# A change to a kernel

A Trainium2 kernel in raw Bass. Each change is traced through the code before it is run; then its result is given, and at the end why.

## The inputs

From the reference program:

~~~python
kernel_name = 'mk_xattn_ffn_d1_seqx_r4_f2c84f'
~~~

The reference program's inputs, by name, type and shape:

~~~text
x: float32 [1, 2048, 256]
ctx_768: float32 [1, 1601, 192]
L0_xattn_Wq: float32 [256, 1024]
L0_xattn_Wk: float32 [192, 1024]
L0_xattn_Wv: float32 [192, 1024]
L0_xattn_Wo: float32 [1024, 256]
L0_xattn_bo: float32 [256]
L0_ffn_router_w: float32 [8, 256]
L0_ffn_w1: float32 [8, 256, 1024]
L0_ffn_b1: float32 [8, 1024]
L0_ffn_w2: float32 [8, 1024, 256]
L0_ffn_b2: float32 [8, 256]
~~~

## The kernel

This version passes the check below. Parts that the changes do not touch are left out, as marked.

~~~python
from contextlib import ExitStack
import concourse.bass as bass
from concourse import mybir
ALU = mybir.AluOpType
ACT = mybir.ActivationFunctionType
AX = mybir.AxisListType
F32 = mybir.dt.float32
F32R = mybir.dt.float32r
BF16 = mybir.dt.bfloat16
I32 = mybir.dt.int32
U32 = mybir.dt.uint32
P = 128
EPS = 1e-5
def raw(ap):
    return ap.bitcast(F32)
class Shapes:
    def __init__(self, x, ctx, wq, router_w, w1):
        self.NT, self.D = x.shape[1], x.shape[2]
        self.NK, self.DC = ctx.shape[1], ctx.shape[2]
        self.DI = wq.shape[1]
        self.DH = 64
        self.H = self.DI // self.DH
        self.TT = self.NT // P
        self.KT = -(-self.NK // P)
        self.NKP = self.KT * P
        self.LAST = self.NK - (self.KT - 1) * P
        self.KD = self.D // P
        self.NP = self.H // 2
        self.QC = 512
# ... lines 30 to 38 stand in the diff
def refine_rstd(dve, var, rstd, tmp, done, count):
    dve.tensor_tensor(tmp, rstd, rstd, ALU.mult).then_inc(done, 1)
    dve.wait_ge(done, count + 1)
    dve.scalar_tensor_tensor(out=tmp, in0=var, scalar=EPS, in1=tmp, op0=ALU.add, op1=ALU.mult).then_inc(done, 1)
    dve.wait_ge(done, count + 2)
    dve.tensor_scalar(tmp, tmp, -0.5, 1.5, ALU.mult, ALU.add).then_inc(done, 1)
# ... lines 45 to 62 stand in the diff
            return ctx.enter_context(nc.sbuf_tensor(name, shape, dt))
        TT, KT, KD, LAST = S.TT, S.KT, S.KD, S.LAST
        HP = P // 2
        x_in = G.x_in
# ... lines 67 to 73 left out
        w_in = [sb(f"w_in{n}", [P, 2, S.DI]) for n in range(2)]
# ... lines 75 to 81 stand in the diff
        s_c, s_cz = sem("p_c_loaded"), sem("p_c_padded")
# ... lines 83 to 88 left out
        s_vev = [sem(f"p_v_copied{i}") for i in range(2)]
# ... lines 90 to 97 stand in the diff
        tjobs = ct + xt
        NTJ = len(tjobs)
        def targets(job):
            src, tiles, k = job
# ... lines 102 to 107 left out
        vjobs = [(kt, half) for kt in range(KT) for half in range(2)]
        LOADS = (48, 16, 48)
        NPJ = 4
        def width(n):
            return S.KC if n < NPJ else S.QC
# ... lines 113 to 122 stand in the diff
                sp.dma_start(c_in[:, 0:KT - 1, 0:S.DC],
                             A["ctx"][0, 0:(KT - 1) * P, :].rearrange("(t p) d -> p t d", p=P)).then_inc(s_c, 16)
                sp.dma_start(c_in[:, 0:KT - 1, S.DC:2 * P],
                             A["ctx"][0, 0:(KT - 1) * P, P:S.DC].rearrange("(t p) d -> p t d", p=P)).then_inc(s_c, 16)
                sp.wait_ge(s_cz, 1)
                sp.dma_start(c_in[0:LAST, KT - 1, 0:S.DC], A["ctx"][0, (KT - 1) * P:S.NK, :]).then_inc(s_c, 16)
                sp.dma_start(c_in[0:LAST, KT - 1, S.DC:2 * P],
                             A["ctx"][0, (KT - 1) * P:S.NK, P:S.DC]).then_inc(s_c, 16)
                def load_split(n, w):
                    sp.dma_start(w_in[n][:, 0, :], A[w][0:P, :]).then_inc(s_w[n], 16)
                    sp.dma_start(w_in[n][0:HP, 1, :], A[w][P:S.DC, :]).then_inc(s_w[n], 16)
                    sp.dma_start(w_in[n][HP:P, 1, :], A[w][P:S.DC, :]).then_inc(s_w[n], 16)
                load_split(0, "wk")
                for g in range(4):
                    t = slice(g * TT // 4, (g + 1) * TT // 4)
                    sp.dma_start(x_in[:, t, :], A["x"][0].rearrange("(t p) d -> p t d", p=P)[:, t, :]).then_inc(s_x[g], 16)
                sp.dma_start(w_in[1][:], A["wq"].rearrange("(k p) n -> p k n", p=P)).then_inc(s_w[1], 16)
                sp.wait_ge(s_wlo, 1)
                load_split(2, "wv")
                def store_weight(n, scr):
                    sp.wait_ge(s_whi, n + 1)
                    sp.wait_ge(s_wlo, n + 1)
                    for k in range(2):
# ... lines 146 to 172 stand in the diff
            @block.gpsimd
            def _(pool):
# ... lines 175 to 181 left out
                pool.affine_select(out=G.pad_bias[:], in_=G.pad_bias[:], compare_op=ALU.is_gt, fill=-10000.0,
# ... lines 183 to 194 stand in the diff
                    pool.tensor_tensor(w_lo[n], w_in[n][:], raw(w_hi[n]), ALU.subtract).then_inc(s_wlo, 1)
            @block.vector
            def _(dve):
                dve.memset(c_in[HP:P, KT - 1, :], 0.0).then_inc(s_cz, 1)
# ... lines 199 to 202 left out
                def lo(j):
# ... lines 204 to 227 left out
                for t in range(TT):
                    dve.tensor_scalar(x_in[:, t, :], x_in[:, t, :], mv[:, t, 0:1], rstd[:, t:t + 1],
                                      ALU.subtract, ALU.mult).then_inc(s_xn, 1)
                for j in range(len(ct), NTJ):
                    for n in proj_before(j):
                        proj_lo(n)
                    lo(j)
                weight_hi(2)
                for n in range(NPJ, 2 * NPJ):
# ... lines 237 to 244 stand in the diff
                    if kt >= VS:
                        dve.wait_ge(s_vst[kt % VS], 16 * (kt // VS))
                    dve.tensor_copy(v_slot[kt % VS][:, 512:1024], ps[4 + (2 * kt + 1) % 4][:]).then_inc(s_vev[1], 1)
                    rough(2 * kt + 1)
            @block.scalar
            def _(act):
                def hi(j):
                    hi_t, lo_t, r0, n = targets(tjobs[j])
                    act.wait_ge(s_ps, j + 1)
# ... lines 254 to 261 stand in the diff
                act.wait_ge(s_mv, TT)
# ... lines 263 to 276 left out
            def _(pe):
# ... lines 278 to 281 left out
                def proj(n):
                    if n >= NPJ:
                        pe.wait_ge(s_stlo, n - NPJ + 1)
                    if n < NPJ:
                        hi, lo, cols = w_hi[0], w_lo[0], slice(n * S.KC, (n + 1) * S.KC)
                        terms = [(hi[:, 0, 0:P], G.c1_hi[:, cols]), (hi[:, 0, 0:P], G.c1_lo[:, cols]), (lo[:, 0, 0:P], G.c1_hi[:, cols]),
                                 (hi[:, 1, 0:P], G.c2[:, cols]), (lo[:, 1, 0:P], G.c2[:, cols])]
                    else:
                        hi, lo, cols = w_hi[1], w_lo[1], slice((n - NPJ) * S.QC, (n - NPJ + 1) * S.QC)
# ... lines 291 to 317 left out
                for j, (kt, half) in enumerate(vjobs):
                    if j < 4:
                        pe.wait_ge(s_stlo, NPJ + j + 1)
                    else:
                        pe.wait_ge(s_vev[half], kt - 1)
                    keys = slice(kt * P, (kt + 1) * P)
                    cols = slice(half * 512, half * 512 + 512)
                    product(ps[4 + j % 4][:], [(c[:, keys], w[:, k, cols]) for c, w, k in (
# ... lines 326 to 346 stand in the diff
        eng.wait_ge(s, count)
# ... lines 348 to 369 stand in the diff
        den_c, rec_c = G.den_c, G.rec_c
        mx = sb("mx", [P, NMU])
# ... lines 372 to 390 stand in the diff
        scores_ready, exp_done, pv_done = sem("scores_ready"), sem("exp_done"), sem("pv_done")
        rough_ready, rough_used = G.rough_ready, G.rough_used
        max_ready, maxt_ready, mrow_ready = (sem(n) for n in ("max_ready", "maxt_ready", "mrow_ready"))
        proj_ready, stage_hi, stage_lo = sem("proj_ready"), sem("stage_hi"), sem("stage_lo")
        summed_dve, summed_pool = sem("summed_dve"), sem("summed_pool")
# ... lines 396 to 409 stand in the diff
                pe.wait_ge(mrow_ready, unit + 1)
            elif s in PROJ_SLOTS and s != PROJ_SLOTS[0]:
                pe.wait_ge(stage_lo, PROJ_JOBS * p + u * len(PROJ_SLOTS) + PROJ_SLOTS.index(s))
            elif s == MROW_SLOT and u < 2 and not last:
# ... lines 414 to 429 stand in the diff
            pe.wait_ge(max_ready, unit + 1)
# ... lines 431 to 441 stand in the diff
            is_q, c = block_of(n)
            if n == 0:
                pe.wait_ge(w_loaded, 32 * pair)
            if is_q:
                cols = slice(c * QC, (c + 1) * QC)
                terms = [(wq_s[:, 2 * part + k, :], xt[:, k, cols])
                         for part, xt in ((0, G.xt_hi), (0, G.xt_lo), (1, G.xt_hi)) for k in range(S.KD)]
            else:
                cols = slice(c * KC, (c + 1) * KC)
                terms = [(wk_s[:, 0, :], G.c1_hi[:, cols]), (wk_s[:, 0, :], G.c1_lo[:, cols]),
                         (wk_s[:, 2, :], G.c1_hi[:, cols]), (wk_s[:, 1, :], G.c2[:, cols]), (wk_s[:, 3, :], G.c2[:, cols])]
# ... lines 453 to 494 stand in the diff
            pool.wait_ge(summed_pool, (unit + 1) * NPL)
# ... lines 496 to 502 left out
        def act_o(act, unit):
            act.wait_ge(pv_done, (unit + 1) * KT)
# ... lines 505 to 510 left out
        def sp_den(sp, unit):
            sp.wait_ge(den_copied, unit + 1)
            for b in range(2):
                sp.dma_start(den_c[8 * b:8 * b + 8, :], den_sb[b * HP:b * HP + 1, :]).then_inc(den_moved, 16)
# ... lines 515 to 517 left out
        def sp_rec(sp, unit):
# ... lines 519 to 521 left out
            for b in range(2):
                sp.dma_start(rec[b * HP:(b + 1) * HP, :], G.rec_scr[b:b + 1, :].to_broadcast([HP, QC])).then_inc(rec_placed, 16)
# ... lines 524 to 537 stand in the diff
            t = tiles[k + 1]
            eng.wait_ge(exp_done, slot + t + 1)
            if k == 0:
                if dve:
                    wait_for(eng, joined, unit)
                else:
                    wait_for(eng, den_ready, unit - 1)
                other = probs[:, (u * KT + tiles[0]) % RING, :]
            else:
# ... lines 547 to 582 stand in the diff
                if s in PROJ_SLOTS and u < 2 and not last:
                    x_wait(pe, p, u, s, last)
                    pe_proj(pe, u * len(PROJ_SLOTS) + PROJ_SLOTS.index(s), p + 1)
# ... lines 586 to 597 stand in the diff
                    by_dve, n = tile_summed((g - RING) % KT)
                    then = p * UNITS + (g - RING) // KT
                    if by_dve:
# ... lines 601 to 607 stand in the diff
                    act_o(act, unit - 1)
                if s == DEN_SLOT and not (first and u == 0):
# ... lines 610 to 643 stand in the diff
            for u in range(UNITS):
                if not (first and u == 0):
                    pool_join(pool, (u - 1) % UNITS, p * UNITS + u - 1)
                for k in range(NPL):
# ... lines 648 to 684 stand in the diff
        G.last_dve_rec = lambda dve: dve_rec(dve, NP * UNITS - 1)
        G.last_sp_rec = lambda sp: sp_rec(sp, NP * UNITS - 1)
# ... lines 687 to 738 stand in the diff
                pool_pair(pool, 0, first=True)
                with pool.Fori(1, NP) as p:
                    pool_pair(pool, p)
                pool_join(pool, UNITS - 1, NP * UNITS - 1)
def phase_output(nc, S, A, G, sem, out):
    TT, D, E, NP, QC = S.TT, S.D, S.E, S.NP, S.QC
# ... lines 745 to 747 left out
    with ExitStack() as ctx:
        def sb(name, shape, dt=F32):
            return ctx.enter_context(nc.sbuf_tensor(name, shape, dt))
        wo_hi, wo_lo = G.wo_hi, G.wo_lo
# ... lines 752 to 783 left out
        with nc.Block() as block:
# ... lines 785 to 814 left out
            def _(pool):
# ... lines 816 to 819 left out
                def lo(b):
# ... lines 821 to 832 left out
            def _(act):
                def hi(b):
# ... lines 835 to 861 left out
            def _(dve):
                def lo(b):
# ... lines 864 to 954 left out
RT = 104
SEARCH_BITS = 30
def phase_experts(nc, S, A, G, sem, out):
    TT, D, E, HT, KD, CAP = S.TT, S.D, S.E, S.HT, S.KD, S.CAP
    ST = -(-CAP // RT)
    TAIL = CAP - (ST - 1) * RT
# ... lines 961 to 965 left out
    rows = [RT] * (ST - 1) + [TAIL]
    with ExitStack() as ctx:
        def sb(name, shape, dt=F32):
            return ctx.enter_context(nc.sbuf_tensor(name, shape, dt))
        def ps(name, shape):
# ... lines 971 to 975 left out
        part = sb("part", [P, 3], BF16)
# ... lines 977 to 979 left out
        before = sb("before", [P, P], BF16)
# ... lines 981 to 984 left out
        tile_no, slot = sb("tile_no", [P, E, TT]), sb("slot", [P, E, TT], BF16)
# ... lines 986 to 1088 left out
        def pe_xgt(pe, e, i, b, n):
# ... lines 1090 to 1096 left out
            bank, tiles = groups[n]
# ... lines 1098 to 1101 left out
        def act_xgt(act, e, n):
            act.wait_ge(xgt_ready, TJ * e + n + 1)
            src, hi, _ = xgt_views(n)
            act.activation(hi, src, ACT.Copy).then_inc(xgt_hi_done, 1)
        def dve_xgt(dve, e, n):
            dve.wait_ge(xgt_hi_done, TJ * e + n + 1)
            src, hi, lo = xgt_views(n)
# ... lines 1109 to 1133 left out
        def pe_y(pe, e, b, j):
# ... lines 1135 to 1138 left out
            bank = (ST * b + j) % 2
# ... lines 1140 to 1368 left out
def build(nc, A, out, debug=None):
    S = Shapes(A["x"], A["ctx"], A["wq"], A["router_w"], A["w1"])
    G = Shared()
    with ExitStack() as top:
        def sem(name):
# ... lines 1374 to 1381 stand in the diff
        G.table = nc.dram_tensor("table", [S.NT, S.D + S.E], F32).ap()
        G.ident = top.enter_context(nc.sbuf_tensor("ident", [P, P], F32))
        G.ones = top.enter_context(nc.sbuf_tensor("ones", [P, P], F32))
        G.pad_bias = top.enter_context(nc.sbuf_tensor("pad_bias", [P, 1], F32))
        G.scores = top.enter_context(nc.sbuf_tensor("scores", [P, S.E, S.TT], F32))
        G.b1_t = top.enter_context(nc.sbuf_tensor("b1_t", [P, S.E * S.HT], F32))
# ... lines 1388 to 1399 stand in the diff
                def sb(name, shape, dt=F32R):
# ... lines 1401 to 1411 stand in the diff
            if debug is None:
                phase_output(nc, S, A, G, sem, out)
        if debug is None:
            phase_experts(nc, S, A, G, sem, out)
# ... lines 1416 to 1418 left out
def kernel(**inputs):
# ... lines 1420 to 1423 left out
    arrays, A = {}, {}
    for name, short in _INS.items():
        a = _np.ascontiguousarray(inputs[name])
        arrays[f"in_{short}"] = a
        A[short] = nc.dram_tensor(f"in_{short}", a.shape, mybir.dt.from_np(a.dtype), kind="ExternalInput").ap()
# ... lines 1429 to 1432 left out
~~~

## The check

Each version is built for the chip and then run in the instruction-level simulator with its race detector on. The run must end, and the outputs must be finite and agree with the reference within bounds. A version can fail by a data race, a semaphore race, a deadlock, NaN or inf, wrong values, a read of memory that it has not written, or a refusal by the build. The simulator fills memory that was never written with NaN and refuses most reads of bytes that still belong to an earlier tile.

## Change 1, to the kernel above

~~~diff
--- before.py
+++ after.py
@@ -30,9 +30,12 @@
         self.QB = self.NT // self.QC
         self.UQ = 2 * self.QC
         self.KC = self.NKP // 4
-        self.MC = 402
-        self.MS = [0, self.MC - 2, self.NK - 2 * self.MC + 2, self.NK - self.MC]
-        assert self.MS[2] <= self.MS[1] + self.MC and self.DC == P + P // 2
+        self.MC = 512
+        self.MF = self.NK // self.MC
+        self.MT = self.NK - self.MF * self.MC
+        self.MT += self.MT % 2
+        self.QT = self.QC // P
+        assert self.QT * self.MT <= self.MC and self.DC == P + P // 2
         self.E, self.HID = router_w.shape[0], w1.shape[2]
         self.HT = self.HID // P
         self.CAP = int(self.NT * 2.0 / self.E) + 1
@@ -45,18 +48,27 @@
     dve.wait_ge(done, count + 3)
     dve.tensor_tensor(rstd, rstd, tmp, ALU.mult).then_inc(done, 1)
     dve.wait_ge(done, count + 4)
-def head_parts(S, G, hd):
-    HP = P // 2
-    q1, q2, k1, k2 = G.q1[hd], G.q2[hd], G.k1[hd], G.k2[hd]
-    return ((q1[0:HP, :], G.q_scr, 0), (q1[HP:P, :], G.q_scr, 0), (q2[0:HP, :], G.q_scr, 1),
-            (k1[0:HP, :], G.k_scr, 0), (k1[HP:P, :], G.k_scr, 1), (k2[0:HP, :], G.k_scr, 0))
-MJOBS = 32
+def rows_of(hd):
+    return slice(hd * (P // 2), (hd + 1) * (P // 2))
+MJOBS = 13
 ROUGH_LEAD = 2
-def rough_scores(S, G, pe, bank, hd, half, j):
-    q0, k0 = half * S.UQ + (j // 4) * P, S.MS[j % 4]
-    pe.matmul(bank[:, 0:S.MC], G.q1[hd][:, q0:q0 + P], G.k1[hd][:, k0:k0 + S.MC], start=True, stop=True).then_inc(G.rough_ready, 1)
-def rough_max(S, G, dve, bank, j):
-    dve.tensor_reduce(G.mx_part[:, j // 4, j % 4:j % 4 + 1], bank[:, 0:S.MC], AX.X, ALU.max).then_inc(G.rough_used, 1)
+def rough_scores(S, G, pe, bank, b, hd, c, j):
+    rows, q0 = rows_of(hd), c * S.QC
+    if j < MJOBS - 1:
+        t, k0 = q0 + (j // S.MF) * P, (j % S.MF) * S.MC
+        last = pe.matmul(bank[:, 0:S.MC], G.q_hi[b][rows, t:t + P], G.k_hi[b][rows, k0:k0 + S.MC], start=True, stop=True)
+    else:
+        for i in range(S.QT):
+            last = pe.matmul(bank[:, i * S.MT:(i + 1) * S.MT], G.q_hi[b][rows, q0 + i * P:q0 + (i + 1) * P],
+                             G.k_hi[b][rows, S.NK - S.MT:S.NK], start=True, stop=True)
+    last.then_inc(G.rough_ready[hd], 1)
+def rough_max(S, G, dve, bank, hd, j):
+    part = G.mx_part[:, hd * S.QT:(hd + 1) * S.QT, :]
+    if j < MJOBS - 1:
+        dve.tensor_reduce(part[:, j // S.MF, j % S.MF:j % S.MF + 1], bank[:, 0:S.MC], AX.X, ALU.max).then_inc(G.rough_used[hd], 1)
+    else:
+        dve.tensor_reduce(part[:, :, S.MF], bank[:, 0:S.QT * S.MT].rearrange("p (t k) -> p t k", k=S.MT), AX.X,
+                          ALU.max).then_inc(G.rough_used[hd], 1)
 def phase_prologue(nc, S, A, G, sem):
     with ExitStack() as ctx:
         def sb(name, shape, dt=F32):
@@ -75,7 +87,6 @@
         w_in.append(w_in[0])
         w_hi = [sb(f"w_hi{n}", [P, 2, S.DI], F32R)[:] for n in range(2)] + [G.wo_hi[:].rearrange("p (k a) n -> p k (a n)", k=2)]
         w_lo = [sb(f"w_lo{n}", [P, 2, S.DI], F32R)[:] for n in range(2)] + [G.wo_lo[:].rearrange("p (k a) n -> p k (a n)", k=2)]
-        v_st = G.v_st
         ps = [ctx.enter_context(nc.psum_tensor(f"pro_ps{i}", [P, 512], F32)) for i in range(8)]
         VS = KT * 2 * P // S.DI
         v_slot = [c_in[:].rearrange("p t c -> p (t c)")[:, i * S.DI:(i + 1) * S.DI] for i in range(VS)]
@@ -90,8 +101,7 @@
         s_vst = [sem(f"p_v_stored{i}") for i in range(VS)]
         s_id, s_ones = sem("p_ident"), sem("p_ones")
         s_rows = sem("p_rows")
-        s_proj, s_sthi, s_stlo, s_head = sem("p_proj_ready"), sem("p_stage_hi"), sem("p_stage_lo"), sem("p_head_loaded")
-        s_sst = [sem(f"p_stage_stored{i}") for i in range(2)]
+        s_proj, s_sthi, s_stlo = sem("p_proj_ready"), sem("p_stage_hi"), sem("p_stage_lo")
         ident = G.ident
         xt = [("x", range(4 * g, 4 * g + 4), k) for g in range(TT // 4) for k in range(KD)]
         ct = [("c", range(4 * g, min(4 * g + 4, KT)), k) for g in range(-(-KT // 4)) for k in range(2)]
@@ -113,10 +123,12 @@
         def proj_before(j):
             return {len(ct): (0, 1), len(ct) + 4: (2, 3)}.get(j, ())
         def rough_after(j):
-            first = len(vjobs) - MJOBS // 2 - ROUGH_LEAD
-            return [2 * (j - first) + i for i in range(2)] if first <= j < first + MJOBS // 2 else []
+            first = len(vjobs) - MJOBS - ROUGH_LEAD
+            return [j - first] if first <= j < first + MJOBS else []
         def stage(n, part):
-            return v_st[:, part, (n % 2) * S.QC:(n % 2) * S.QC + width(n)].bitcast(F32R)
+            if n < NPJ:
+                return (G.k_hi, G.k_lo)[part][0][:, n * S.KC:(n + 1) * S.KC]
+            return (G.q_hi, G.q_lo)[part][0][:, (n - NPJ) * S.QC:(n - NPJ + 1) * S.QC]
         with nc.Block() as block:
             @block.sync
             def _(sp):
@@ -146,27 +158,15 @@
                         for part, w in ((0, w_hi[n]), (1, w_lo[n])):
                             sp.dma_start(scr[:, :, part, k, :].rearrange("h p c -> p h c"),
                                          raw(w[:, k, :]).rearrange("p (h c) -> p h c", c=P)).then_inc(s_wst, 16)
-                def store_blocks(blocks, scr, w):
-                    for c, n in enumerate(blocks):
-                        sp.wait_ge(s_stlo, n + 1)
-                        for part in range(2):
-                            sp.dma_start(scr[0, part, :, c * w:(c + 1) * w], raw(stage(n, part))).then_inc(s_sst[n % 2], 16)
                 def store_v(kt):
                     sp.wait_ge(s_vev[0], kt + 1)
                     sp.wait_ge(s_vev[1], kt + 1)
                     sp.dma_start(G.v_scr[:, kt, :], v_slot[kt % VS]).then_inc(s_vst[kt % VS], 16)
                 store_weight(0, G.wk_scr)
-                store_blocks(range(NPJ), G.k_scr, S.KC)
-                store_blocks(range(NPJ, 2 * NPJ), G.q_scr, S.QC)
-                for b in range(2):
-                    sp.wait_ge(s_sst[b], 32 * NPJ)
-                for dst, scr, part in head_parts(S, G, 0):
-                    sp.dma_start(raw(dst), scr[0, part, 0:HP, :]).then_inc(s_head, 16)
                 for kt in range(KT):
                     store_v(kt)
                     if kt == KT // 2:
                         store_weight(1, G.wq_scr)
-                sp.wait_ge(s_head, 96)
                 sp.wait_ge(s_wst, 128)
                 for i in range(VS):
                     sp.wait_ge(s_vst[i], 16 * len(range(i, KT, VS)))
@@ -183,12 +183,12 @@
                                    base=LAST, pattern=[[0, 1]], channel_multiplier=-1).then_inc(s_ones, 1)
                 pool.wait_ge(s_id, 2)
                 pool.wait_ge(s_ones, 3)
-                n = 0
-                for b in range(2):
-                    for rows, value in ((G.k2[b][HP:P, :], 0.0), (G.q2[b][HP:P, :], 0.0), (G.k2[b][HP:HP + 1, 0:S.NK], 1.0)):
-                        pool.memset(raw(rows), value).then_inc(s_rows, 1)
-                        n += 1
-                        pool.wait_ge(s_rows, n)
+                pool.memset(raw(G.m_rows[:]), 0.0).then_inc(s_rows, 1)
+                pool.memset(raw(G.ones_row[:]), 0.0).then_inc(s_rows, 1)
+                pool.wait_ge(s_rows, 2)
+                for hd in range(2):
+                    pool.memset(raw(G.ones_row[hd * HP:hd * HP + 1, :]), 1.0).then_inc(s_rows, 1)
+                    pool.wait_ge(s_rows, 3 + hd)
                 for n in range(3):
                     pool.wait_ge(s_w[n], LOADS[n])
                     pool.wait_ge(s_whi, n + 1)
@@ -237,8 +237,9 @@
                     proj_lo(n)
                 def rough(job):
                     for j in rough_after(job):
-                        dve.wait_ge(G.rough_ready, j + 1)
-                        rough_max(S, G, dve, ps[j % 2], j)
+                        for hd in range(2):
+                            dve.wait_ge(G.rough_ready[hd], j + 1)
+                            rough_max(S, G, dve, ps[hd], hd, j)
                 for kt in range(KT):
                     rough(2 * kt)
                     dve.wait_ge(s_v, 2 * kt + 2)
@@ -254,8 +255,6 @@
                     act.activation(hi_t, ps[j % 4][:, 0:n], ACT.Copy).then_inc(s_hi, 1)
                 def proj_hi(n):
                     act.wait_ge(s_proj, n + 1)
-                    if n >= 2:
-                        act.wait_ge(s_sst[n % 2], 32 * (n // 2))
                     act.activation(stage(n, 0), ps[4 + n % 4][:, 0:width(n)], ACT.Copy).then_inc(s_sthi, 1)
                 for j in range(len(ct)):
                     hi(j)
@@ -326,21 +325,21 @@
                         (G.c1_hi, w_hi[2], 0), (G.c1_lo, w_hi[2], 0), (G.c1_hi, w_lo[2], 0), (G.c2, w_hi[2], 1),
                         (G.c2, w_lo[2], 1))]).then_inc(s_v, 1)
                     for r in rough_after(j):
-                        if r == 0:
-                            pe.wait_ge(s_head, 96)
-                        if r >= 2:
-                            pe.wait_ge(G.rough_used, r - 1)
-                        rough_scores(S, G, pe, ps[r % 2], 0, 0, r)
+                        for hd in range(2):
+                            if r == 0:
+                                pe.wait_ge(s_stlo, 2 * NPJ)
+                            else:
+                                pe.wait_ge(G.rough_used[hd], r)
+                            rough_scores(S, G, pe, ps[hd], 0, hd, 0, r)
 UNITS = 4
 LAG = 2
 RING = 4
-DVE_TILES = (2, 5, 9, 12)
-POOL_TILES = (0, 1, 3, 4, 6, 7, 8, 10, 11)
+DVE_TILES = (2, 3, 7, 12)
+POOL_TILES = (0, 1, 4, 5, 6, 8, 9, 10, 11)
 PROJ_SLOTS = (4, 6, 8, 10)
 DEN_SLOT, MROW_SLOT = 3, 11
 REC_SLOT, NORM_SLOT = 7, 12
 MAHEAD = 3
-PLACES = 3
 PROJ_JOBS = 2 * len(PROJ_SLOTS)
 def wait_for(eng, s, count):
     if not (isinstance(count, int) and count <= 0):
@@ -348,22 +347,25 @@
 def tile_summed(t):
     tiles = DVE_TILES if t in DVE_TILES else POOL_TILES
     return t in DVE_TILES, max(tiles.index(t), 1)
+def rough_job(u, s, last):
+    ahead = 1 if s < MJOBS - MAHEAD else 2
+    if last and u + ahead >= UNITS:
+        return None
+    return (s + MAHEAD) % MJOBS, ahead
 def phase_attention(nc, S, A, G, sem):
-    KT, DH, NP, UQ, QC, KC, MC = S.KT, S.DH, S.NP, S.UQ, S.QC, S.KC, S.MC
+    KT, DH, NP, UQ, QC, KC = S.KT, S.DH, S.NP, S.UQ, S.QC, S.KC
     HP = P // 2
     SLOTS = UNITS * KT
     SCALE = float(DH) ** -0.5
-    NMU = UQ // P
+    NMU = 2 * S.QT
     ND, NPL = len(DVE_TILES) - 1, len(POOL_TILES) - 1
-    assert SLOTS % RING == 0
+    assert SLOTS % RING == 0 and KT == MJOBS and UNITS == S.QB
     with ExitStack() as ctx:
         def sb(name, shape, dt=F32):
             return ctx.enter_context(nc.sbuf_tensor(name, shape, dt))
         wq_s = sb("wq_s", [P, 4, P], F32R)
         wk_s = sb("wk_s", [P, 4, P], F32R)
-        st_hi = sb("st_hi", [P, 2, QC], F32R)
-        st_lo = sb("st_lo", [P, 2, QC], F32R)
-        probs = sb("probs", [P, RING, UQ])
+        probs = G.x_in[:].rearrange("p t d -> p (t d)").rearrange("p (r q) -> p r q", r=RING)
         acc_d = sb("acc_d", [P, UQ])
         acc_p = sb("acc_p", [P, 2, UQ])
         den_sb = G.den_sb
@@ -372,19 +374,19 @@
         m_row = sb("m_row", [NMU, P], F32R)
         o_n = G.v_st[:, 0, :].rearrange("p (a q) -> p a q", a=2)
         o_sb, rec = G.v_st[:, 1, 0:QC], G.v_st[:, 1, QC:2 * QC]
-        vh = [sb(f"vh{b}", [P, KT, DH]) for b in range(2)]
-        G.k1.append(sb("k1_1", [P, S.NKP], F32R))
-        G.q1.append(sb("q1_1", [P, S.NT], F32R))
-        k1, q1 = G.k1, G.q1
-        k2, q2 = G.k2, G.q2
+        v0 = sb("v0", [P, NP * S.D])
+        v = [v0[:, 0:KT * P].rearrange("p (t d) -> p t d", d=P), sb("v1", [P, KT, P])[:]]
+        wo_in = v0[:].rearrange("p (h d) -> p h d", d=S.D)
+        G.k_hi.append(sb("k_hi1", [P, S.NKP], F32R)[:])
+        G.k_lo.append(sb("k_lo1", [P, S.NKP], F32R)[:])
+        G.q_hi.append(sb("q_hi1", [P, S.NT], F32R)[:])
+        G.q_lo.append(sb("q_lo1", [P, S.NT], F32R)[:])
+        k_hi, k_lo, q_hi, q_lo = G.k_hi, G.k_lo, G.q_hi, G.q_lo
         ps_s = ctx.enter_context(nc.psum_tensor("ps_s", [P, 2, 2 * QC], F32))
         ps_m = ctx.enter_context(nc.psum_tensor("ps_m", [P, 2, QC], F32))
         ps_o = ctx.enter_context(nc.psum_tensor("ps_o", [P, QC], F32))
         ps_x = ctx.enter_context(nc.psum_tensor("ps_x", [P, QC], F32))
-        w_loaded = sem("w_loaded")
-        qk_loaded = [sem(f"qk_loaded{b}") for b in range(2)]
-        v_loaded = [sem(f"v_loaded{b}") for b in range(2)]
-        stage_stored = [sem(f"stage_stored{b}") for b in range(2)]
+        w_loaded, v_loaded = sem("w_loaded"), sem("v_loaded")
         mrow_placed = sem("mrow_placed")
         o_stored = [sem(f"o_stored{b}") for b in range(2)]
         den_moved, rec_stored, rec_placed = sem("den_moved"), sem("rec_stored"), sem("rec_placed")
@@ -396,14 +398,6 @@
         joined = sem("joined")
         wo_loaded, wo_hi_done, wo_split = sem("wo_loaded"), sem("wo_hi_done"), sem("wo_split")
         den_ready, den_copied, rec_ready, o_copied, o_ready = sem("den_ready"), sem("den_copied"), sem("rec_ready"), sem("o_copied"), sem("o_ready")
-        def rough_places():
-            return [(j, j * KT * PLACES // MJOBS) for j in range(MJOBS)]
-        def rough_jobs(u, s, last):
-            ahead = 1 if s < KT - MAHEAD else 2
-            place = (s + MAHEAD) % KT
-            if last and u + ahead >= UNITS:
-                return []
-            return [(j, ahead, at % PLACES) for j, at in rough_places() if at // PLACES == place]
         def x_wait(pe, p, u, s, last):
             unit = UNITS * p + u
             if s == DEN_SLOT:
@@ -414,16 +408,19 @@
                 pe.wait_ge(stage_lo, PROJ_JOBS * p + (u + 1) * len(PROJ_SLOTS))
             else:
                 wait_for(pe, den_copied, unit)
-        def pe_rough(pe, hd, half, j, count):
-            wait_for(pe, rough_used, count - 1)
-            rough_scores(S, G, pe, ps_m[:, j % 2, :], hd, half, j)
+        def pe_rough(pe, b, c, j, count):
+            for hd in range(2):
+                wait_for(pe, rough_used[hd], count)
+                rough_scores(S, G, pe, ps_m[:, hd, :], b, hd, c, j)
         def dve_rough(dve, j, unit, count):
             if j == 0:
                 wait_for(dve, max_ready, unit)
-            dve.wait_ge(rough_ready, count + 1)
-            rough_max(S, G, dve, ps_m[:, j % 2, :], j)
+            for hd in range(2):
+                dve.wait_ge(rough_ready[hd], count + 1)
+                rough_max(S, G, dve, ps_m[:, hd, :], hd, j)
         def dve_max(dve, unit):
-            dve.wait_ge(rough_used, (unit + 1) * MJOBS)
+            for hd in range(2):
+                dve.wait_ge(rough_used[hd], (unit + 1) * MJOBS)
             wait_for(dve, maxt_ready, unit)
             dve.tensor_reduce(mx[:], G.mx_part[:], AX.X, ALU.max).then_inc(max_ready, 1)
         def pe_maxt(pe, unit):
@@ -431,11 +428,13 @@
             pe.transpose(ps_x[0:NMU, 0:P], mx[:], G.ident[:]).then_inc(maxt_ready, 1)
         def act_mrow(act, unit):
             act.wait_ge(maxt_ready, unit + 1)
-            wait_for(act, mrow_placed, 16 * unit)
+            wait_for(act, mrow_placed, 32 * unit)
             act.activation(m_row[:], ps_x[0:NMU, 0:P], ACT.Copy, scale=-1.0).then_inc(mrow_ready, 1)
-        def sp_mrow(sp, unit, hd, half):
+        def sp_mrow(sp, unit, u):
             sp.wait_ge(mrow_ready, unit + 1)
-            sp.dma_start(raw(q2[hd][HP:HP + 1, half * UQ:(half + 1) * UQ]), raw(m_row[:])).then_inc(mrow_placed, 16)
+            for hd in range(2):
+                sp.dma_start(raw(G.m_rows[hd * HP:hd * HP + 1, u % 2, :]),
+                             raw(m_row[hd * S.QT:(hd + 1) * S.QT, :])).then_inc(mrow_placed, 16)
         def block_of(n):
             return n % 2 == 0, n // 2
         def pe_proj(pe, n, pair):
@@ -453,42 +452,45 @@
             for i, (w, m) in enumerate(terms):
                 last = pe.matmul(ps_x[:, 0:QC if is_q else KC], w, m, start=(i == 0), stop=(i == len(terms) - 1))
             last.then_inc(proj_ready, 1)
-        def act_proj(act, n, count):
-            w = QC if block_of(n)[0] else KC
+        def stage(n, b):
+            is_q, c = block_of(n)
+            w = QC if is_q else KC
+            return w, [x[b][:, c * w:(c + 1) * w] for x in ((q_hi, q_lo) if is_q else (k_hi, k_lo))]
+        def act_proj(act, n, b, count):
+            w, (hi, lo) = stage(n, b)
             act.wait_ge(proj_ready, count + 1)
-            wait_for(act, stage_stored[n % 2], 16 * (count - n % 2))
-            act.activation(st_hi[:, n % 2, 0:w], ps_x[:, 0:w], ACT.Copy).then_inc(stage_hi, 1)
-        def dve_proj(dve, n, count):
-            w = QC if block_of(n)[0] else KC
+            act.activation(hi, ps_x[:, 0:w], ACT.Copy).then_inc(stage_hi, 1)
+        def dve_proj(dve, n, b, count):
+            w, (hi, lo) = stage(n, b)
             dve.wait_ge(stage_hi, count + 1)
-            dve.tensor_tensor(st_lo[:, n % 2, 0:w], ps_x[:, 0:w], raw(st_hi[:, n % 2, 0:w]), ALU.subtract).then_inc(stage_lo, 1)
-        def sp_proj(sp, n, pair, count):
-            is_q, c = block_of(n)
-            sp.wait_ge(stage_lo, count + 1)
-            scr, w = (G.q_scr, QC) if is_q else (G.k_scr, KC)
-            for part, st in ((0, st_hi), (1, st_lo)):
-                sp.dma_start(scr[pair, part, :, c * w:(c + 1) * w], raw(st[:, n % 2, 0:w])).then_inc(stage_stored[n % 2], 16)
+            dve.tensor_tensor(lo, ps_x[:, 0:w], raw(hi), ALU.subtract).then_inc(stage_lo, 1)
         def sp_load_w(sp, pair):
             sp.dma_start(raw(wq_s[:]), G.wq_scr[pair].rearrange("p a k c -> p (a k) c")).then_inc(w_loaded, 16)
             sp.dma_start(raw(wk_s[:]), G.wk_scr[pair].rearrange("p a k c -> p (a k) c")).then_inc(w_loaded, 16)
-        def sp_load_head(sp, pair, hd):
-            sp.dma_start(vh[hd][:], G.v_scr.rearrange("p t (h d) -> h p t d", d=DH)[2 * pair + hd]).then_inc(v_loaded[hd], 16)
-            rows = slice(hd * HP, (hd + 1) * HP)
-            if not (isinstance(pair, int) and pair == 0 and hd == 0):
-                for n, (dst, scr, part) in enumerate(head_parts(S, G, hd)):
-                    if hd == 0 and n % 3 == 0:
-                        sp.wait_ge(stage_stored[n // 3], 16 * PROJ_JOBS * pair)
-                    sp.dma_start(raw(dst), scr[pair, part, rows, :]).then_inc(qk_loaded[hd], 16)
-        def pe_pv(pe, g, slot, unit, pair):
-            hd, s = g // (2 * KT), g % KT
+        def sp_load_v(sp, pair, b):
+            sp.dma_start(v[b], G.v_scr.rearrange("p t (h d) -> h p t d", d=P)[pair]).then_inc(v_loaded, 16)
+        def pe_scores(pe, g, u, s, b, unit):
+            keys, qs = slice(s * P, (s + 1) * P), slice(u * QC, (u + 1) * QC)
+            for n, (k, q) in enumerate(((k_hi, q_hi), (k_lo, q_hi), (k_hi, q_lo))):
+                for hd in range(2):
+                    r = rows_of(hd)
+                    pe.matmul(ps_s[:, g % 2, hd * QC:(hd + 1) * QC], k[b][r, keys], q[b][r, qs], start=(n == 0), stop=False)
+            if s == 0:
+                pe.wait_ge(mrow_placed, 32 * (unit + 1))
+            for hd in range(2):
+                r = rows_of(hd)
+                pe.matmul(ps_s[:, g % 2, hd * QC:(hd + 1) * QC], G.ones_row[r, :], G.m_rows[r, u % 2, :],
+                          start=False, stop=True).then_inc(scores_ready, 1)
+        def pe_pv(pe, g, slot, unit, pair, b):
+            s = g % KT
             pe.wait_ge(exp_done, slot + 1)
             if s == 0:
-                if g % (2 * KT) == 0:
-                    pe.wait_ge(v_loaded[hd], 16 * (pair + 1))
+                if g == 0:
+                    pe.wait_ge(v_loaded, 16 * (pair + 1))
                 wait_for(pe, o_copied, unit)
-            for b in range(2):
-                last = pe.matmul(ps_o[b * HP:b * HP + DH, :], vh[hd][:, s, :], probs[:, g % RING, b * QC:(b + 1) * QC],
-                                 start=(s == 0), stop=(s == KT - 1))
+            for hd in range(2):
+                last = pe.matmul(ps_o[hd * HP:hd * HP + DH, :], v[b][:, s, hd * DH:(hd + 1) * DH],
+                                 probs[:, g % RING, hd * QC:(hd + 1) * QC], start=(s == 0), stop=(s == KT - 1))
             last.then_inc(pv_done, 1)
         def pool_join(pool, u, unit):
             pool.wait_ge(summed_dve, (unit + 1) * ND)
@@ -524,14 +526,11 @@
         def dve_norm(dve, unit, u):
             dve.wait_ge(rec_placed, 32 * (unit + 1))
             dve.wait_ge(o_copied, unit + 1)
-            wait_for(dve, o_stored[u % 2], 16 * (unit - u % 2))
+            wait_for(dve, o_stored[u % 2], 8 * (unit - u % 2))
             dve.tensor_tensor(o_n[:, u % 2, :], o_sb, rec, ALU.mult).then_inc(o_ready, 1)
         def sp_store_o(sp, unit, pair, u):
-            hd, q0 = u // 2, (u % 2) * UQ
             sp.wait_ge(o_ready, unit + 1)
-            for b in range(2):
-                sp.dma_start(G.o_scr[pair, hd * HP:(hd + 1) * HP, q0 + b * QC:q0 + (b + 1) * QC],
-                             o_n[b * HP:(b + 1) * HP, u % 2, :]).then_inc(o_stored[u % 2], 16)
+            sp.dma_start(G.o_scr[pair, :, u * QC:(u + 1) * QC], o_n[:, u % 2, :]).then_inc(o_stored[u % 2], 16)
         def add_tile(eng, k, u, unit, slot, dve=False):
             tiles, done = (DVE_TILES, summed_dve) if dve else (POOL_TILES, summed_pool)
             acc = acc_d[:] if dve else acc_p[:, u % 2, :]
@@ -547,36 +546,23 @@
                 eng.wait_ge(done, unit * (len(tiles) - 1) + k)
                 other = acc
             eng.tensor_tensor(acc, other, probs[:, (u * KT + t) % RING, :], ALU.add).then_inc(done, 1)
-        def pe_pair(pe, p, first=False, last=False):
+        def pe_pair(pe, p, b, first=False, last=False):
             for g in range(SLOTS):
                 u, s = divmod(g, KT)
-                hd, half = divmod(u, 2)
                 unit, slot = p * UNITS + u, p * SLOTS + g
-                jobs = rough_jobs(u, s, last)
-                def rough(place):
-                    for j, ahead, at in jobs:
-                        if at != place:
-                            continue
-                        nu = (u + ahead) % UNITS
-                        if j == 0 and nu % 2 == 0:
-                            pe.wait_ge(qk_loaded[nu // 2], 96 * (p + (u + ahead) // UNITS + (nu // 2)))
-                        pe_rough(pe, *divmod(nu, 2), j, (unit + ahead) * MJOBS + j)
-                rough(0)
-                if s == 0:
-                    pe.wait_ge(mrow_placed, 16 * (unit + 1))
+                job = rough_job(u, s, last)
                 if not (first and g < 2):
                     pe.wait_ge(exp_done, slot - 1)
-                keys = slice(s * P, (s + 1) * P)
-                for b in range(2):
-                    qs = slice(half * UQ + b * QC, half * UQ + (b + 1) * QC)
-                    out = ps_s[:, g % 2, b * QC:(b + 1) * QC]
-                    pe.matmul(out, k1[hd][:, keys], q1[hd][:, qs], start=True, stop=False)
-                    mm = pe.matmul(out, k2[hd][:, keys], q2[hd][:, qs], start=False, stop=True)
-                    if b:
-                        mm.then_inc(scores_ready, 1)
-                    rough(b + 1)
+                pe_scores(pe, g, u, s, b, unit)
+                if job:
+                    j, ahead = job
+                    other = u + ahead >= UNITS
+                    if j == 0 and u + ahead == UNITS:
+                        pe.wait_ge(stage_lo, PROJ_JOBS * (p + 1))
+                    pe_rough(pe, 1 - b if other else b, (u + ahead) % UNITS, j, (unit + ahead) * MJOBS + j)
                 if not (first and g < LAG):
-                    pe_pv(pe, (g - LAG) % SLOTS, slot - LAG, p * UNITS + (g - LAG) // KT, p if g >= LAG else p - 1)
+                    pe_pv(pe, (g - LAG) % SLOTS, slot - LAG, p * UNITS + (g - LAG) // KT, p if g >= LAG else p - 1,
+                          b if g >= LAG else 1 - b)
                 if s == DEN_SLOT and not (first and u == 0):
                     x_wait(pe, p, u, s, last)
                     pe_den(pe, (u - 1) % UNITS, unit - 1)
@@ -586,12 +572,12 @@
                 if s == MROW_SLOT and not (last and u == UNITS - 1):
                     x_wait(pe, p, u, s, last)
                     pe_maxt(pe, unit + 1)
-        def act_pair(act, p, first=False, last=False):
+        def act_pair(act, p, b, first=False, last=False):
             for g in range(SLOTS):
                 u, s = divmod(g, KT)
                 if last and u == 1 and s == 1:
                     act.wait_ge(wo_loaded, 16)
-                    act.activation(G.wo_hi[:], G.wo_in, ACT.Copy).then_inc(wo_hi_done, 1)
+                    act.activation(G.wo_hi[:], wo_in, ACT.Copy).then_inc(wo_hi_done, 1)
                 unit, slot = p * UNITS + u, p * SLOTS + g
                 if not (first and g < RING):
                     act.wait_ge(pv_done, slot - RING + 1)
@@ -601,7 +587,7 @@
                         act.wait_ge(summed_dve, then * ND + n)
                     else:
                         act.wait_ge(summed_pool, then * NPL + n)
-                act.wait_ge(scores_ready, slot + 1)
+                act.wait_ge(scores_ready, 2 * slot + 2)
                 act.activation(probs[:, g % RING, :], ps_s[:, g % 2, :], ACT.Exp,
                                bias=G.pad_bias[:, 0:1] if s == KT - 1 else 0.0, scale=SCALE).then_inc(exp_done, 1)
                 if s == LAG - 1 and not (first and u == 0):
@@ -610,34 +596,31 @@
                     act_den(act, unit - 1)
                 if s in PROJ_SLOTS and u < 2 and not last:
                     n = u * len(PROJ_SLOTS) + PROJ_SLOTS.index(s)
-                    act_proj(act, n, PROJ_JOBS * p + n)
+                    act_proj(act, n, 1 - b, PROJ_JOBS * p + n)
                 if s == MROW_SLOT and not (last and u == UNITS - 1):
                     act_mrow(act, unit + 1)
-        def dve_pair(dve, p, first=False, last=False):
+        def dve_pair(dve, p, b, first=False, last=False):
             for g in range(SLOTS):
                 u, s = divmod(g, KT)
                 unit, slot = p * UNITS + u, p * SLOTS + g
-                jobs = rough_jobs(u, s, last)
+                job = rough_job(u, s, last)
                 if s == KT - MAHEAD and not (last and u == UNITS - 1):
                     dve_max(dve, unit + 1)
-                def rough(*places):
-                    for j, ahead, at in jobs:
-                        if at in places:
-                            dve_rough(dve, j, unit + ahead, (unit + ahead) * MJOBS + j)
-                rough(0)
                 if s == 0 and not (first and u == 0):
                     add_tile(dve, ND - 1, (u - 1) % UNITS, unit - 1, slot - KT, dve=True)
                 if s - 1 in DVE_TILES[1:]:
                     add_tile(dve, DVE_TILES.index(s - 1) - 1, u, unit, slot - s, dve=True)
                 if s - 1 in PROJ_SLOTS and u < 2 and not last:
                     n = u * len(PROJ_SLOTS) + PROJ_SLOTS.index(s - 1)
-                    dve_proj(dve, n, PROJ_JOBS * p + n)
-                rough(1, 2)
+                    dve_proj(dve, n, 1 - b, PROJ_JOBS * p + n)
+                if job:
+                    j, ahead = job
+                    dve_rough(dve, j, unit + ahead, (unit + ahead) * MJOBS + j)
                 if s == REC_SLOT and not (first and u == 0):
                     dve_rec(dve, unit - 1)
                 if last and u == 1 and s == 2:
                     dve.wait_ge(wo_hi_done, 1)
-                    dve.tensor_tensor(G.wo_lo[:], G.wo_in, raw(G.wo_hi[:]), ALU.subtract).then_inc(wo_split, 1)
+                    dve.tensor_tensor(G.wo_lo[:], wo_in, raw(G.wo_hi[:]), ALU.subtract).then_inc(wo_split, 1)
                 if s == NORM_SLOT and not (first and u == 0):
                     dve_norm(dve, unit - 1, (u - 1) % UNITS)
         def pool_pair(pool, p, first=False):
@@ -648,37 +631,28 @@
                     add_tile(pool, k, u, p * UNITS + u, p * SLOTS + u * KT)
         def sp_ahead(sp, u):
             if u == 0:
-                sp.dma_start(G.wo_in, A["wo"].rearrange("(h p) n -> p h n", p=P)).then_inc(wo_loaded, 16)
+                sp.dma_start(wo_in, A["wo"].rearrange("(h p) n -> p h n", p=P)).then_inc(wo_loaded, 16)
             if u == 2:
-                sp.wait_ge(wo_split, 1)
                 for b in range(2):
-                    sp.wait_ge(o_stored[b], 64 * (NP - 1) + 32 * (1 - b))
+                    sp.wait_ge(o_stored[b], 32 * (NP - 1) + 16 * (1 - b))
                 sp.dma_start(G.ot0[:, 0:NP - 1, :], G.o_scr[0:NP - 1, :, 0:QC].rearrange("h p q -> p h q")).then_inc(G.ot_ahead, 16)
-        def sp_pair(sp, p, first=False, last=False):
+        def sp_pair(sp, p, b, first=False, last=False):
             if not last:
                 wait_for(sp, proj_ready, PROJ_JOBS * p)
                 sp_load_w(sp, p + 1)
             if not first:
                 sp.wait_ge(pv_done, p * SLOTS)
-                sp_load_head(sp, p, 1)
+            if not last:
+                sp_load_v(sp, p + 1, 1 - b)
             for u in range(UNITS):
                 unit = p * UNITS + u
                 if last:
                     sp_ahead(sp, u)
-                if u == 2 and not last:
-                    sp.wait_ge(pv_done, p * SLOTS + 2 * KT)
-                    sp_load_head(sp, p + 1, 0)
-                blocks = range(u * len(PROJ_SLOTS), (u + 1) * len(PROJ_SLOTS)) if u < 2 and not last else []
                 if not (first and u == 0):
                     sp_den(sp, unit - 1)
-                for n in blocks[:1]:
-                    sp_proj(sp, n, p + 1, PROJ_JOBS * p + n)
-                if not (first and u == 0):
                     sp_rec(sp, unit - 1)
-                for n in blocks[1:]:
-                    sp_proj(sp, n, p + 1, PROJ_JOBS * p + n)
                 if not (last and u == UNITS - 1):
-                    sp_mrow(sp, unit + 1, *divmod((u + 1) % UNITS, 2))
+                    sp_mrow(sp, unit + 1, u + 1)
                 if not (first and u == 0):
                     sp_store_o(sp, unit - 1, p if u else p - 1, (u - 1) % UNITS)
         G.last_den = lambda sp: sp_den(sp, NP * UNITS - 1)
@@ -687,52 +661,45 @@
         G.last_norm = lambda dve: dve_norm(dve, NP * UNITS - 1, UNITS - 1)
         def last_store(sp):
             sp_store_o(sp, NP * UNITS - 1, NP - 1, UNITS - 1)
-            sp.wait_ge(o_stored[1], 64 * NP)
+            sp.wait_ge(o_stored[1], 32 * NP)
         G.last_store = last_store
+        def all_pairs(eng, pair):
+            pair(eng, 0, 0, first=True)
+            with eng.Fori(0, NP // 2 - 1) as i:
+                pair(eng, 2 * i + 1, 1)
+                pair(eng, 2 * i + 2, 0)
+            pair(eng, NP - 1, 1, last=True)
         with nc.Block() as block:
             @block.sync
             def _(sp):
-                sp_load_head(sp, 0, 0)
-                sp_mrow(sp, 0, 0, 0)
-                sp_load_head(sp, 0, 1)
-                sp_pair(sp, 0, first=True)
-                with sp.Fori(1, NP - 1) as p:
-                    sp_pair(sp, p)
-                sp_pair(sp, NP - 1, last=True)
+                sp_load_v(sp, 0, 0)
+                sp_mrow(sp, 0, 0)
+                all_pairs(sp, sp_pair)
                 for b in range(2):
-                    sp.wait_ge(o_stored[b], 64 * NP - 32 * b)
+                    sp.wait_ge(o_stored[b], 32 * NP - 16 * b)
                 sp.wait_ge(G.ot_ahead, 16)
             @block.tensor
             def _(pe):
                 pe_maxt(pe, 0)
-                for j, ahead in [(j, 1) for j, at in rough_places() if at // PLACES < MAHEAD]:
+                for j in range(MAHEAD):
                     pe_rough(pe, 0, 1, j, MJOBS + j)
-                pe_pair(pe, 0, first=True)
-                with pe.Fori(1, NP - 1) as p:
-                    pe_pair(pe, p)
-                pe_pair(pe, NP - 1, last=True)
+                all_pairs(pe, pe_pair)
                 for g in range(SLOTS - LAG, SLOTS):
-                    pe_pv(pe, g, (NP - 1) * SLOTS + g, NP * UNITS - 1, NP - 1)
+                    pe_pv(pe, g, (NP - 1) * SLOTS + g, NP * UNITS - 1, NP - 1, 1)
                 pe.wait_ge(den_copied, NP * UNITS - 1)
                 pe_den(pe, UNITS - 1, NP * UNITS - 1)
             @block.scalar
             def _(act):
                 act_mrow(act, 0)
-                act_pair(act, 0, first=True)
-                with act.Fori(1, NP - 1) as p:
-                    act_pair(act, p)
-                act_pair(act, NP - 1, last=True)
+                all_pairs(act, act_pair)
                 act_o(act, NP * UNITS - 1)
                 act_den(act, NP * UNITS - 1)
             @block.vector
             def _(dve):
                 dve_max(dve, 0)
-                for j, ahead in [(j, 1) for j, at in rough_places() if at // PLACES < MAHEAD]:
+                for j in range(MAHEAD):
                     dve_rough(dve, j, 1, MJOBS + j)
-                dve_pair(dve, 0, first=True)
-                with dve.Fori(1, NP - 1) as p:
-                    dve_pair(dve, p)
-                dve_pair(dve, NP - 1, last=True)
+                all_pairs(dve, dve_pair)
                 add_tile(dve, ND - 1, UNITS - 1, NP * UNITS - 1, NP * SLOTS - KT, dve=True)
             @block.gpsimd
             def _(pool):
@@ -1374,8 +1341,6 @@
             return top.enter_context(nc.semaphore(name))
         G.wq_scr = nc.dram_tensor("wq_scr", [S.NP, P, 2, 2, P], F32).ap()
         G.wk_scr = nc.dram_tensor("wk_scr", [S.NP, P, 2, 2, P], F32).ap()
-        G.q_scr = nc.dram_tensor("q_scr", [S.NP, 2, P, S.NT], F32).ap()
-        G.k_scr = nc.dram_tensor("k_scr", [S.NP, 2, P, S.NKP], F32).ap()
         G.v_scr = nc.dram_tensor("v_scr", [P, S.KT, S.DI], F32).ap()
         G.rec_scr = nc.dram_tensor("rec_scr", [2, S.QC], F32).ap()
         G.o_scr = nc.dram_tensor("o_scr", [S.NP, P, S.NT], F32).ap()
@@ -1388,12 +1353,11 @@
         with ExitStack() as first:
             def lasting(name, shape, dt=F32R):
                 return first.enter_context(nc.sbuf_tensor(name, shape, dt))
-            G.x_in = lasting("x_in", [P, S.TT, S.D], F32)
-            G.wo_in = G.x_in[:, 0:S.NP, :]
+            q0 = lasting("q0", [P, 2, S.NT])
             G.v_st = lasting("v_st", [P, 2, S.DI], F32)
             G.den_sb = lasting("den_sb", [P, S.QC], F32)
             G.den_c, G.rec_c = (lasting(n, [16, 2 * S.QC // 16], F32) for n in ("den_c", "rec_c"))
-            G.ot0 = G.x_in[:].rearrange("p t d -> p (t d)").rearrange("p (h q) -> p h q", q=S.QC)
+            G.ot0 = raw(q0[:]).rearrange("p a n -> p (a n)").rearrange("p (h q) -> p h q", q=S.QC)
             G.wo_hi, G.wo_lo = lasting("wo_hi", [P, S.NP, S.D]), lasting("wo_lo", [P, S.NP, S.D])
             G.ot_ahead = sem("ot_ahead")
             with ExitStack() as att:
@@ -1401,11 +1365,14 @@
                     return att.enter_context(nc.sbuf_tensor(name, shape, dt))
                 G.xt_hi, G.xt_lo = sb("xt_hi", [P, S.KD, S.NT]), sb("xt_lo", [P, S.KD, S.NT])
                 G.c1_hi, G.c1_lo, G.c2 = sb("c1_hi", [P, S.NKP]), sb("c1_lo", [P, S.NKP]), sb("c2", [P, S.NKP])
-                G.k2 = [sb(f"k2_{b}", [P, S.NKP]) for b in range(2)]
-                G.q2 = [sb(f"q2_{b}", [P, S.NT]) for b in range(2)]
-                G.k1, G.q1 = [sb("k1_0", [P, S.NKP])], [sb("q1_0", [P, S.NT])]
+                G.x_in = sb("x_in", [P, S.TT, S.D], F32)
+                k0 = sb("k0", [P, 2, S.NKP])
+                G.k_hi, G.k_lo = [k0[:, 0, :]], [k0[:, 1, :]]
+                G.q_hi, G.q_lo = [q0[:, 0, :]], [q0[:, 1, :]]
+                G.m_rows, G.ones_row = sb("m_rows", [P, 2, S.QC]), sb("ones_row", [P, P])
                 G.mx_part = sb("mx_part", [P, S.UQ // P, 4], F32)
-                G.rough_ready, G.rough_used = sem("rough_ready"), sem("rough_used")
+                G.rough_ready = [sem(f"rough_ready{hd}") for hd in range(2)]
+                G.rough_used = [sem(f"rough_used{hd}") for hd in range(2)]
                 phase_prologue(nc, S, A, G, sem)
                 if debug != "prologue":
                     phase_attention(nc, S, A, G, sem)
~~~

### Trace

1. Hunks in order.
 - Shapes: MC=512, MF, MT, QT.
 - rough_scores/rough_max: two heads per job on banks `ps[0]`/`ps[1]`, `rough_ready[hd]`, `rough_used[hd]`, MJOBS=13.
 - Prologue: `stage` writes k_hi/k_lo/q_hi/q_lo buffer 0 directly; the DRAM staging, `s_sst` and `s_head` go; pool memsets fill `m_rows` and `ones_row`.
 - Constants: DVE_TILES, POOL_TILES, one rough job per slot.
 - Attention buffers: `probs` on `x_in`, `v0`/`v1`, `wo_in` on `v0`, second q/k buffers; one `v_loaded`.
 - Scores: K=64 per head, plus a ones_row x m_rows term; `scores_ready` rises by 2 per slot.
 - mrow: two DMAs, 32 per unit. o stores: one DMA per unit.
 - Loop: `all_pairs`, Fori over two pairs. SP: `sp_load_v` one pair ahead.
 - build: q_scr/k_scr removed, x_in moved, `ot0` on `q0`.

2. Sizes. KT==MJOBS gives KT=13, NKP=1664; UNITS==QB gives NT=2048. The old assert gives NK<=1604, so MF=3 and MT<=68; 4*68=272<=512. Jobs 0..11 cover tiles 0..3 by chunks 0..2, and job 12 covers the tail with four outputs in one bank. `part[:, :, S.MF]` is column 3 of four. The pieces cover all real keys.

3. SBUF. Lasting: q0 16384, v_st 8192, den_sb 2048, den_c and rec_c 512, wo_hi/lo 16384, together 43520 bytes. Attention-lasting: xt 32768, c1/c2 19968, x_in 16384, k0 13312, m_rows 4096, ones_row 512, mx_part 128, reaching 130688. Attention: about 61.5 KB, reaching about 192 KB. With DI=1024, D=256, small top tensors remain. The Trainium skill's SBUF page leaves about 208 KiB usable (212992 bytes). It fits.

4. PSUM. ps_s takes 4 banks, ps_m 2, ps_o 1, ps_x 1: eight. Do the two heads, being different row tiles (partitions 0-63 and 64-127), write one bank together? `ps_s[:, g % 2, hd * QC:...]` gives each head its own 2 KiB bank, and so does `ps_m[:, hd, :]`. The row-tile collision of the skill's PSUM page does not arise. Each bank gets one start at n==0, three adds and a stop.

5. Prologue rough. first=26-13-2=11, so jobs 11..23 issue r=0..12. r=0 waits `s_stlo` 8, after all hi and lo blocks of buffer 0. For r=1, `rough_used[hd]` must be 1, which DVE gives at the previous job. DVE calls rough(2*kt) before its wait on s_v and rough(2*kt+1) after its copies, and PE issues product then rough in job order; no cycle appears. After r=12 each rough_used is 13, which `dve_max(dve, 0)` awaits.

6. Steady rough. s=0..9 gives j=3..12 with ahead 1; s=10,11,12 gives j=0,1,2 with ahead 2. The preloop does j=0..2 for unit 1, with counts 13..15. PE waits `rough_used[hd]` >= count, so the bank is free. At s=10 DVE first does dve_max(unit+1), all 13 jobs being done, then job 0 overwrites mx_part after max_ready. At u=2, s=10, PE waits `stage_lo` 8(p+1), so the next pair's q/k are written. Last pair: u=2 with ahead 2 gives None.

7. Are projections into buffer 1-b early? Pair p-1's scores from it precede the projection matmul on PE, and ACT waits on its `proj_ready`. The skill states that matmuls complete in program order. Closed.

8. m_rows. It is zeroed whole, then rows 0 and 64 of ones_row are set to 1, with waits 2, 3, 4 on s_rows. DMA sizes: [4,128] to [1,512] per head. act_mrow(unit) waits mrow_placed 32*unit before overwriting m_row, so only one unit's two DMAs are in flight when PE awaits 32*(unit+1): the full sum. Overwriting parity u%2 two units later follows pe_maxt, hence follows the old scores. Closed.

9. scores_ready: slot 0 needs 2, slot 51 needs 104; `2 * slot + 2` matches. dve_norm's `8 * (unit - u % 2)`: unit 4 gives 32, unit 5 gives 32, unit 6 gives 48, equal to 16 per earlier store of that parity. End: 32*8=256 for b=0, 240 for b=1, one store being left for last_store. Matches.

10. Tile sums. DVE adds tile 3 at s=4, tile 7 at s=8, and tile 12 at the next s=0. ACT slot 6 waits for n=1 on tile 2, which DVE serves once exp 3 is done. Pool keeps the nine other tiles. No cycle.

11. Aliases. probs is 4*1024=4096 floats, as is x_in; the prologue block has ended. `wo_in` overwrites v[0] at the last pair; pair 6 read v[0], and SP waits `pv_done` p*SLOTS first. `ot0` overwrites q0 at u=2 of pair 7, which uses buffer 1; pair 6's reads are finished by then. Both close.

12. v loads. Is one semaphore enough for two buffers? SP starts with `sp_load_v(sp, 0, 0)`, then `sp_mrow(sp, 0, 0)`, then sp_pair(0): `wait_for(sp, proj_ready, 0)` emits nothing, `sp_load_w`, then `sp_load_v(sp, p + 1, 1 - b)`, the load of pair 1. The only wait between the two v loads is `mrow_ready` 1, which comes from dve_max, pe_maxt and act_mrow; none of them waits on v_loaded. So both loads can be in flight, each adding 16 to `v_loaded`.

13. PE awaits `v_loaded, 16 * (pair + 1)` = 16 at g=2 of pair 0. Can another increment meet it? The skill's DMA page says a DMA's increments arrive as separate engines finish, completion is not FIFO per issuing engine, and two in-flight DMAs sharing a semaphore can fill the count early. Some of load 1's increments may thus replace missing ones of load 0, and PE may read v[0] before it has landed. The old `v_loaded[hd]` kept one load per semaphore.

14. Does a later pair order this? In pair 1, SP waits pv_done 52, then issues load 2. pv 51 is issued by PE at g=1 of pair 1, while PE's wait for load 1 (32) comes at g=2. So that `pv_done` wait does not place load 2 behind PE's wait for 32. The same holds of the `pv_done` waits through pair 5's issue of load 6 and pair 6's issue of load 7. `pv_done` protects the destination buffer, not the semaphore.

15. Weighing. Shapes, space, banks, rough counts and aliases close, and no deadlock is found. The fault is the shared `v_loaded`, first met at PE's wait for 16 while the loads of pairs 0 and 1 are unordered. Stale v data would be its consequence; the wait itself is the ambiguous event. The forecast is a semaphore race on `v_loaded`.

Verdict before the run: it fails with a semaphore race (chance of passing: 10 in 100).

### Result

The version failed with a semaphore race.

~~~text
SemaphoreRace: PE (I-1245) waits for semaphore $139 v_loaded >= 16, which can be met by SP (I-856) (incremented it to 16) and also by SP (I-862) (incremented it to 32): on hardware the wait may pass after either.
~~~

## Trying a fix

Steps 12 and 13 found it: I-856 is the pair 0 load, I-862 the pair 1 load, and I-1245 is PE's wait for 16 on the one `v_loaded`. Each buffer needs its own semaphore, counted in loads of that buffer's parity.

~~~diff
--- before.py
+++ after.py
@@ -387,5 +387,6 @@
         ps_o = ctx.enter_context(nc.psum_tensor("ps_o", [P, QC], F32))
         ps_x = ctx.enter_context(nc.psum_tensor("ps_x", [P, QC], F32))
-        w_loaded, v_loaded = sem("w_loaded"), sem("v_loaded")
+        w_loaded = sem("w_loaded")
+        v_loaded = [sem(f"v_loaded{b}") for b in range(2)]
         mrow_placed = sem("mrow_placed")
         o_stored = [sem(f"o_stored{b}") for b in range(2)]
@@ -469,5 +470,5 @@
             sp.dma_start(raw(wk_s[:]), G.wk_scr[pair].rearrange("p a k c -> p (a k) c")).then_inc(w_loaded, 16)
         def sp_load_v(sp, pair, b):
-            sp.dma_start(v[b], G.v_scr.rearrange("p t (h d) -> h p t d", d=P)[pair]).then_inc(v_loaded, 16)
+            sp.dma_start(v[b], G.v_scr.rearrange("p t (h d) -> h p t d", d=P)[pair]).then_inc(v_loaded[b], 16)
         def pe_scores(pe, g, u, s, b, unit):
             keys, qs = slice(s * P, (s + 1) * P), slice(u * QC, (u + 1) * QC)
@@ -487,5 +488,5 @@
             if s == 0:
                 if g == 0:
-                    pe.wait_ge(v_loaded, 16 * (pair + 1))
+                    pe.wait_ge(v_loaded[b], 8 * (pair + 2 - b))
                 wait_for(pe, o_copied, unit)
             for hd in range(2):
~~~

Buffer 0 waits for 16, 32, 48, 64 at pairs 0, 2, 4, 6, and buffer 1 for the same counts at pairs 1, 3, 5, 7. The next load of a buffer follows `pv_done` of the pair that read it, hence follows PE's wait. The loop counts stay linear in `pair`. The `mrow_placed` and `o_stored` counts recount cleanly; what remains is a fault that the early stop hid, perhaps in a left-out line. Chance of passing: 85 in 100.

The patched version passed the check.

The run confirms that one `v_loaded` per buffer, with the wait `8 * (pair + 2 - b)`, clears the message, and shows no second fault behind it; the patched version was not run on a chip. The patch cures the fault. It gives up no overlap and no part of the change, since pair `p + 1` is still loaded during pair `p`, and costs one more semaphore. No other printed place needs the same repair.

## Why change 1 failed

The rule is in the Trainium skill's DMA page: each load adds its 16 as separate engines finish, so two loads in flight on one semaphore can fill the count early. In the kernel before the change, `v_loaded[hd]` counted each head's loads apart, and a `pv_done` wait that follows PE's wait separated successive loads of a head. A chip could be harmed, since PE could read `v[0]` before it had landed (not run).

The trace in hindsight. The forecast of the trace was right. Step 12 decided it, with step 13. The last sentence of step 4 miscounts: in a slot a bank of `ps_s` gets four matmuls, namely the start, two adds and a third add that carries the stop, and in `ps_m` job 12 puts four matmuls with `start=True` on disjoint columns of one bank. This does no harm, since none of those four adds to an earlier one. Step 3 takes the remaining top-level tensors as small, and step 10 rests partly on left-out lines of `pool_join`. The pass of the patched version, with all else unchanged, settles the space, bank, count and deadlock doubts as far as the check goes. It does not settle them for the chip.

To carry over. When loads into alternating buffers are moved a round ahead, check that the next load on the same semaphore is issued after the wait for the previous load, or after the increments that this wait counts. A wait that frees the destination buffer does not by itself give that order. Where neither order holds and the first load must be awaited alone, a semaphore for each load in flight removes the doubt, and so does an added wait before the second load is issued.
